# A change to a kernel

A Trainium2 kernel in raw Bass. Each change is traced through the code before it is run; then its result is given, and at the end why.

## The inputs

From the reference program:

~~~python
kernel_name = 'mk_perceiver_d2_seqx_r8_e969d4'
~~~

The reference program's inputs, by name, type and shape:

~~~text
x: float32 [16, 64, 256]
ctx_512: float32 [16, 128, 64]
L0_xattn_Wq: float32 [2048, 256]
L0_xattn_w_kc_q: float32 [16, 128, 192]
L0_xattn_w_kc_kv: float32 [16, 128, 64]
L0_xattn_W_qr: float32 [16, 192, 64]
L0_xattn_W_kr: float32 [16, 64, 64]
L0_xattn_Wo: float32 [256, 2048]
L0_attn_Wq: float32 [256, 256]
L0_attn_Wk: float32 [256, 256]
L0_attn_Wv: float32 [256, 256]
L0_attn_Wo: float32 [256, 256]
L0_ffn_SU_ug: float32 [256]
L0_ffn_SU_dp: float32 [1024]
L0_ffn_Wscale_ug: float32 [2048]
L0_ffn_Wscale_dp: float32 [256]
L0_ffn_W_up: float32 [1024, 256]
L0_ffn_W_gate: float32 [1024, 256]
L0_ffn_W_down: float32 [256, 1024]
L1_xattn_Wq: float32 [256, 256]
L1_xattn_Wkv_expand: float32 [512, 64]
L1_xattn_Wout: float32 [256, 256]
L1_attn_W_qkv: float32 [8192, 256]
L1_attn_W_z: float32 [4096, 256]
L1_attn_W_a: float32 [32, 256]
L1_attn_W_b: float32 [32, 256]
L1_attn_conv_w: float32 [8192, 4]
L1_attn_A_log: float32 [32]
L1_attn_dt_bias: float32 [32]
L1_attn_norm_w: float32 [128]
L1_attn_W_out: float32 [256, 4096]
L1_ffn_gate_w: float32 [32, 256]
L1_ffn_Wg: float32 [32, 96, 256]
L1_ffn_Wu: float32 [32, 96, 256]
L1_ffn_Wd: float32 [32, 256, 96]
~~~

## The kernel

This version passes the check below. Parts that the changes do not touch are left out, as marked.

~~~python
import numpy as np
import concourse.bass as bass
from concourse import mybir
from contextlib import ExitStack
F32 = mybir.dt.float32
ALU = mybir.AluOpType
ACT = mybir.ActivationFunctionType
AX = mybir.AxisListType
P = 128
B, S, D = 16, 64, 256
TILES = B * S // P
DC = D // P
# ... lines 13 to 19 left out
HK, HV, DK = 16, 32, 128
# ... lines 21 to 26 left out
def shape_constants():
# ... lines 28 to 42 left out
    had = np.array([[(-1.0) ** bin(a & b).count("1") for b in range(P)] for a in range(P)])
    put("had", had)
    put("nhad", -had)
# ... lines 46 to 83 left out
        bn = sb(root, "bn", [P, 4, 6])
# ... lines 85 to 99 left out
        def C(name, rows=P):
            o, n = CONST_AT[name]
            return con[0:rows, o:o + n]
# ... lines 103 to 122 left out
def phase1(nc, d, sb, semaphores, C, over, X, HT, PS, con, carrier, bn, mv, ve, rstd, hn, kvr, kvT, ctT, TTd, W2, weights, early, b1, q):
# ... lines 124 to 126 left out
    with ExitStack() as ctx:
# ... lines 128 to 151 left out
        with nc.Block() as block:
# ... lines 153 to 355 left out
            def _(v):
                def norm_stats(t):
# ... lines 358 to 363 left out
                    v.tensor_scalar(ve[:, p, :], mv[:, p, 1:2], 1e-5, None, ALU.add).then_inc(s["stats"], 1)
# ... lines 365 to 373 left out
                def rope(u, f):
# ... lines 375 to 386 left out
                    v.tensor_tensor(rot[:, f, 1, :], rc[:, f, :], rd[:, f, :], ALU.add).then_inc(done, 1)
# ... lines 388 to 391 left out
                    v.tensor_tensor(rot[:, f, 2, :], re[:, f, :], rf[:, f, :], ALU.add).then_inc(done, 1)
                def latent(k):
# ... lines 394 to 398 left out
                    if k == 2:
                        v.wait_ge(s["kvd"], 2)
                        v.tensor_tensor(kvT[:, :, :], kvT[:, :, :], cxr[:, :, :], ALU.add).then_inc(s["kv"], 1)
# ... lines 402 to 405 left out
                    if k == 5:
                        v.wait_ge(s["kvd"], 4)
                        v.tensor_tensor(kvr[:, :, :], kvr[:, :, :], cr[:, :, :], ALU.add).then_inc(s["kv"], 1)
                def butterfly(k):
# ... lines 410 to 419 left out
                    v.tensor_tensor(o0[:, :, 0, :], a0[:, :, 0, :], a0[:, :, 1, :], ALU.add).then_inc(s["prep"], 1)
# ... lines 421 to 437 left out
def phase2(nc, d, sb, semaphores, C, over, each, X, HT, PS, carrier, bn, mv, ve, rstd, hn, kvr, kvT, ctT, TTd, W2, weights, early, yA, acc, th, b1, q):
# ... lines 439 to 441 left out
    with ExitStack() as ctx:
# ... lines 443 to 479 left out
        with nc.Block() as block:
# ... lines 481 to 492 left out
            def _(pe):
                def fold_down():
                    for k in range(4):
                        mm = pe.matmul(PS[:, 4 + k, :], C("had"), dn[:, 2 * k:2 * k + 2, :], start=True, stop=True)
# ... lines 497 to 620 left out
                def hadamard(t):
                    p, n = at(t)
                    pe.wait_ge(s[f"hT{p}"], n * 4 + 2)
                    for c in range(DC):
                        pe.matmul(PS[:, 2 * p + 1, c * P:(c + 1) * P], C("had"), hT[:, p, 0, :], start=True, stop=False)
                        mm = pe.matmul(PS[:, 2 * p + 1, c * P:(c + 1) * P], C("nhad" if c else "had"), hT[:, p, 1, :],
# ... lines 627 to 801 left out
            def _(v):
# ... lines 803 to 810 left out
                def sums_x(t, b):
# ... lines 812 to 814 left out
                    v.tensor_reduce(r, probs_x(p, b), AX.X, ALU.add).then_inc(s[f"nr{p}"], 1)
                    v.wait_ge(s[f"nr{p}"], n * 8 + 2 * b + 1)
                    v.reciprocal(r, r).then_inc(s[f"nr{p}"], 1)
                def residual(t, q):
                    p, n = at(t)
                    v.wait_ge(s[f"out{p}"], n * 4 + q + 1)
                    v.tensor_tensor(X[:, t, :], X[:, t, :], bank(p, q % 2)[:, 0:D], ALU.add).then_inc(s[f"res{p}"], 1)
                def stats(t, q):
# ... lines 823 to 831 left out
                    v.tensor_scalar(ve[:, p, :], mv[:, p, 1:2], 1e-5, None, ALU.add).then_inc(s[f"stats{p}"], 1)
# ... lines 833 to 845 left out
                def mask_spread(t, a):
# ... lines 847 to 849 left out
                    v.tensor_tensor(x, both(p).rearrange("p (h s) -> p h s", s=S), over(C("tril" if a == 0 else "neg"), NH),
                                    ALU.mult if a == 0 else ALU.add).then_inc(sem, 1)
                    v.wait_ge(sem, at0 + 1)
                    v.tensor_reduce(mx[:, p, :], x, AX.X, ALU.max).then_inc(sem, 1)
                def sums(t, a):
# ... lines 855 to 857 left out
                    v.tensor_reduce(r, probs(p), AX.X, ALU.add).then_inc(sem, 1)
                    v.wait_ge(sem, at0 + 1)
                    v.reciprocal(r, r).then_inc(sem, 1)
                def w_conv(k):
                    for i in range(3):
# ... lines 863 to 868 left out
                        v.scalar_tensor_tensor(a0, p0, wc[:, 0, 4 * k + 2 - i:4 * k + 3 - i], a0, ALU.mult, ALU.add).then_inc(s["w_conv"], 1)
                def w_silu(k):
                    v.wait_ge(s["w_th"], k + 1)
                    v.scalar_tensor_tensor(yA[:, k, :], th[:, k % 2, :], 1.0, acc[:, k % 2, :], ALU.add, ALU.mult).then_inc(s["w_y"], 1)
                def glu(t, b):
# ... lines 874 to 876 left out
                    v.scalar_tensor_tensor(y, b2[:, p, b * 512:(b + 1) * 512], 1.0, bank(p, 1), ALU.add, ALU.mult).then_inc(s[f"fy{p}"], 1)
# ... lines 878 to 907 left out
def phase3(nc, d, sb, semaphores, C, over, each, X, HT, PS, carrier, early, yA, acc, th, bn, mv, ve, rstd, hn, wg0):
    TK = B * S
    with ExitStack() as ctx:
# ... lines 911 to 922 left out
        gm = sb(ctx, "gm", [P, 2, TILES, S])
# ... lines 924 to 931 left out
        z2 = sb(ctx, "z2", [P, TILES, 2, DK])
# ... lines 933 to 951 left out
        s = semaphores(ctx, "ab_mm ab_v ab_a ab_p ab_b ab_g ab_r win vin zin cin oin nin nws pj tap conv th y zz zt z2 u16 qq kk dg nr nm rr gj gm dps e ed et av pd "
                            "d1 sin sub d3 t16 x xs yy tu mt zs ct mss o us ms gz fz og0 og1 ogt ogs wo xa todd wof vt vc zero sx gin nst nrt nap", "p3_")
# ... lines 954 to 991 left out
        with nc.Block() as block:
# ... lines 993 to 1078 left out
            def _(pe):
                def project(h, q):
# ... lines 1081 to 1095 left out
                    elif h > 2:
                        pe.wait_ge(s["z2"], h * 4 + q - 5)
# ... lines 1098 to 1103 left out
                def project_z(j, m):
# ... lines 1105 to 1110 left out
                    elif j == 0:
                        pe.wait_ge(s["z2"], (1, 3)[m - 2])
                    elif j == LAST:
                        pe.wait_ge(s["z2"], j * 4 + max(0, m - 1))
                    elif m == 1 or m == 3:
                        pe.wait_ge(s["z2"], j * 4 + (m + 1) // 2)
# ... lines 1117 to 1124 left out
                def decay_sums(h):
                    for hv in range(2):
                        pe.wait_ge(s["gm"], h * 2 + hv + 1)
                        if hv == 0 and h == 1:
                            pe.wait_ge(s["e"], 2)
                            pe.wait_ge(s["z2"], 2)
# ... lines 1131 to 1134 left out
                        pe.matmul(PS[:, 6 + hv, :], C("after"), flat(gm[:, hv, :, :]), start=True, stop=True).then_inc(s["dps"], 1)
# ... lines 1136 to 1169 left out
                def cross(j):
                    pe.wait_ge(s["t16"], j * 64 + 64)
                    if j + 1 < HK:
                        pe.wait_ge(s["e"], j * 2 + 4)
                    else:
                        pe.wait_ge(s["xa"], j * 2 - 2)
                    for n in range(TILES):
                        for b in range(2):
                            for hv in range(2):
                                r, w = slice(64 * b, 64 * b + S), place(hv, b)
                                mm = pe.matmul(PS[w:w + S, 6 + hv, n * 2 * SUB:(n + 1) * 2 * SUB], AT[r, j % 2, hv, n, :],
                                               left(T[r, :, :, :])[:, hv * TILES + n, :, :], start=True, stop=True)
                    mm.then_inc(s["x"], 1)
                def grow(j):
                    pe.wait_ge(s["xs"], j * 3 + 2)
                    pe.wait_ge(s["u16"], j * 128 + 128)
                    for n in range(TILES):
                        for b in range(2):
                            for hv in range(2):
                                r, w = slice(64 * b, 64 * b + S), place(hv, b)
                                mm = pe.matmul(PS[r, 6 + hv, 256 + n * 2 * SUB:256 + (n + 1) * 2 * SUB], TT16[w:w + S, hv, n, :],
                                               Xs[w:w + S, hv * TILES + n, :], start=True, stop=True)
                    mm.then_inc(s["yy"], 1)
                def lower_cross(j):
                    pe.wait_ge(s["tu"], j + 1)
                    pe.wait_ge(s["todd"], j * 64 + 64)
                    for n in range(TILES):
                        for b in range(2):
                            for hv in range(2):
                                r, w = slice(64 * b, 64 * b + S), place(hv, b)
                                mm = pe.matmul(PS[w:w + S, 6 + hv, n * 2 * SUB:(n + 1) * 2 * SUB], AT[r, j % 2, hv, n, :], T[r, hv, n, 0:2 * SUB],
                                               start=True, stop=True)
                    mm.then_inc(s["x"], 1)
                def mix(j):
                    pe.wait_ge(s["pd"], j * 2 + 2)
                    if j == 0:
                        pe.wait_ge(s["z2"], 4)
                    if j + 1 < HK:
                        pe.wait_ge(s["dg"], j * 2 + 3)
                    else:
                        pe.wait_ge(s["ogs"], j * 2)
                    for n in range(TILES):
                        for b in range(2):
                            for hv in range(2):
                                r, w = slice(64 * b, 64 * b + S), place(hv, b)
                                mm = pe.matmul(PS[w:w + S, 4 + hv, n * S:(n + 1) * S], T[r, hv, n, :], PT[r, j % 2, hv, n, :],
                                               start=(n == 0), stop=(n == TILES - 1))
                    mm.then_inc(s["mt"], 2)
                def correct(j):
                    pe.wait_ge(s["xs"], j * 3 + 3)
                    pe.wait_ge(s["zs"], j + 1)
                    for n in range(TILES):
                        for b in range(2):
                            for hv in range(2):
                                w, m = place(hv, b), hv * TILES + n
                                mm = pe.matmul(PS[w:w + 2 * SUB, 4 + hv, n * S + 2 * SUB:(n + 1) * S], Xs[w:w + S, m, :], Zs[w:w + S, hv, n, :],
                                               start=False, stop=True, skip_group_check=True)
                    mm.then_inc(s["ct"], 1)
                def outs(j):
                    pe.wait_ge(s["mss"], j * 2 + 2)
                    pe.wait_ge(s["vc"], j * 2 + 2)
                    for n in range(TILES):
                        for b in range(2):
                            for hv in range(2):
                                w = slice(64 * b, 64 * b + S)
                                r = w if hv == 0 else slice(64 * (1 - b), 64 * (1 - b) + S)
                                mm = pe.matmul(PS[w, obank(hv) + n // 4, (n % 4) * P:(n % 4 + 1) * P], Ms[r, hv, n, :], V[r, hv, n, :],
                                               start=True, stop=True)
                                if n == TILES - 1 and b == 1:
                                    mm.then_inc(s["o"], 1)
                def turn_out(g, hv):
                    pe.wait_ge(s[f"og{hv}"], g + 1)
                    if hv == 1:
                        if g < LAST:
                            pe.wait_ge(s["vc"], g * 2 + 4)
                        else:
                            pe.wait_ge(s["xa"], g * 2 - 1)
                    b0 = 4 if hv == 0 else 2
                    for n in range(TILES):
                        mm = pe.transpose(PS[:, b0 + n // 4, (n % 4) * P:(n % 4 + 1) * P], dl[:, hv, n, :], C("ident"))
                    mm.then_inc(s["ogt"], 1)
                def project_out(g, m):
                    if m == 0:
                        pe.wait_ge(s["ogs"], g * 2 + 2)
                        pe.wait_ge(s["wof"], g + 1)
                        if g + 2 < HK:
                            pe.wait_ge(s["av"], g * 2 + 6)
                            pe.wait_ge(s["pd"], g * 2 + 6)
                    if m == 2 and g < LAST:
                        pe.wait_ge(s["gz"], g * 2 + 3)
                    if m == 2 and g == LAST:
                        pe.wait_ge(s["xa"], g * 2)
                    for w in range(2):
                        n = 2 * m + w
                        for hv in range(2):
                            mm = pe.matmul(PS[:, wbank(m), w * D:(w + 1) * D], ogT[:, hv, n * P:(n + 1) * P], wo[:, hv, :],
                                           start=(hv == 0), stop=(hv == 1))
                    if m % 2:
                        mm.then_inc(s["wo"], 1)
                def step(j):
                    h, g = j + 1, j - 1
                    project(h, 0)
                    project(h, 1)
                    turn_v(j, 1)
                    decay_sums(h)
# ... lines 1275 to 1285 stand in the diff
                    mix(j)
                    project_z(j, 0)
                    correct(j)
                    project(h, 7)
                    outs(j)
                    project_z(j, 1)
                    project_z(j, 2)
                    project_z(j, 3)
                    for m in range(4):
                        project_out(g, m)
                    turn_v(h, 0)
                def project_ab():
                    n = TILES - 1
                    for k in range(DC):
                        mm = pe.matmul(PS[:, 5, n * 2 * HV:(n + 1) * 2 * HV], HT[:, k, n * P:(n + 1) * P], wab[:, k, :],
                                       start=(k == 0), stop=(k == DC - 1))
                    mm.then_inc(s["ab_mm"], 1)
                project_ab()
                project(0, 1)
                project(0, 3)
                project(0, 5)
                decay_sums(0)
                scores(0)
                project(0, 6)
                project_z(0, 0)
                project(0, 7)
                project_z(0, 1)
                turn_v(0, 0)
                def first():
                    project(1, 0)
                    turn_v(0, 1)
                    project(1, 1)
                    project_z(0, 2)
                    decay_sums(1)
                    project(1, 2)
                    project_z(0, 3)
                    project(1, 3)
                    project(1, 4)
                    cross(0)
                    scores(1)
                    grow(0)
                    project(1, 5)
                    lower_cross(0)
                    mix(0)
                    project(1, 6)
                    correct(0)
                    project(1, 7)
                    outs(0)
                    turn_v(1, 0)
                def last():
                    j, g = LAST, LAST - 1
                    turn_v(j, 1)
                    project_z(j, 0)
                    turn_out(g, 0)
                    project_z(j, 1)
                    turn_out(g, 1)
                    cross(j)
                    project_z(j, 2)
                    grow(j)
                    project_out(g, 0)
                    lower_cross(j)
                    mix(j)
                    project_z(j, 3)
                    correct(j)
                    project_out(g, 1)
                    outs(j)
                    project_out(g, 2)
                    project_out(g, 3)
                first()
                for j in range(1, LAST):
                    step(j)
                last()
                turn_out(LAST, 0)
                turn_out(LAST, 1)
                for m in range(4):
                    project_out(LAST, m)
            @block.scalar
            def _(a):
                def tap(h, q):
                    c, f = q // 2, q % 2
                    if q == 0:
                        a.wait_ge(s["cin"], h * 16 + 16)
                    a.wait_ge(s["pj"], nth(h, q) + 1)
                    a.wait_ge(s["y"], nth(h, q) - 1)
                    a.activation(acc[:, flows(h, q), :], PS[:, qbank(h, q), :], ACT.Copy, scale=wc[:, h % 2, 4 * c + 3:4 * c + 4]).then_inc(s["tap"], 1)
                def tanh(h, q):
                    a.wait_ge(s["conv"], nth(h, q) * 3 + 3)
                    a.activation(th[:, flows(h, q), :], acc[:, flows(h, q), :], ACT.Tanh, scale=0.5).then_inc(s["th"], 1)
                def tanh_z(j, m):
                    a.wait_ge(s["zz"], j * 4 + m + 1)
                    if j * 4 + m >= 2:
                        a.wait_ge(s["z2"], j * 4 + m - 1)
                    a.activation(thz[:, m % 2, :], PS[:, zbank(j, m), :], ACT.Tanh, scale=0.5).then_inc(s["zt"], 1)
                def decays(h):
                    for hv in range(2):
                        a.wait_ge(s["dps"], h * 2 + hv + 1)
                        if hv == 0 and h > 0:
                            a.wait_ge(s["ed"], h * 2)
                        a.activation(E[:, hv, :, :], bank(6 + hv), ACT.Exp).then_inc(s["e"], 1)
                def keep_X(j):
                    a.wait_ge(s["x"], j * 2 + 1)
                    for c in range(2):
                        a.activation(Xs[:, :, c * SUB:(c + 1) * SUB].rearrange("p (h n) s -> p h n s", h=2),
                                     PS[:, 6:8, 0:256].rearrange("p h (n c s) -> p h n c s", c=2, s=SUB)[:, :, :, c, :], ACT.Copy,
                                     scale=C("rows")[:, c:c + 1]).then_inc(s["xs"], 1)
                def keep_lower(j):
                    a.wait_ge(s["x"], j * 2 + 2)
                    a.activation(flat2(Xs[:, :, :]).rearrange("p (h n) -> p h n", h=2), PS[:, 6:8, 0:256], ACT.Copy, scale=C("rows")[:, 2:3]).then_inc(s["xs"], 1)
                def keep_Z(j):
                    a.wait_ge(s["mt"], j * 2 + 2)
                    a.activation(matrices(Zs[:, :, :, :]), wide(4).rearrange("p (m s) -> p m s", s=S)[:, :, 2 * SUB:S],
                                 ACT.Copy).then_inc(s["zs"], 1)
                def square_o(j, hv):
                    a.wait_ge(s["o"], j * 2 + hv + 1)
                    if j > 0:
                        a.wait_ge(s["ms"], j * 4 - 3 + hv)
                    a.activation(so[:, hv, :], wide(obank(hv)), ACT.Square).then_inc(s["us"], 1)
                def keep_v(h, hv):
                    a.wait_ge(s["vt"], h * 2 + hv + 1)
                    if h > 0:
                        a.wait_ge(s["o"], h * 2 - 2 + hv + 1)
                    if hv == 0:
                        a.activation(flat(V[:, 0, :, :]), wide(2), ACT.Copy).then_inc(s["vc"], 1)
                    else:
                        a.activation(flat(V[64:P, 1, :, :]), wide(2)[0:64, :], ACT.Copy)
                        a.activation(flat(V[0:64, 1, :, :]), wide(2)[64:P, :], ACT.Copy).then_inc(s["vc"], 1)
                def swap_scale(h):
                    a.wait_ge(s["rr"], h * 7 + 5)
                    if h > 1:
                        a.wait_ge(s["mss"], h * 2 - 2)
                    a.activation(skx[64:P, h % 2, :], sk[0:64, h % 2, :], ACT.Copy)
                    a.activation(skx[0:64, h % 2, :], sk[64:P, h % 2, :], ACT.Copy).then_inc(s["sx"], 1)
                def scale_wo(g):
                    a.wait_ge(s["oin"], g * 16 + 16)
                    a.activation(wo[:, :, :], wo[:, :, :], ACT.Copy, scale=nw[:, :]).then_inc(s["wof"], 1)
                def keep_out(g, hv):
                    a.wait_ge(s["ogt"], g * 2 + hv + 1)
                    if g > 0:
                        a.wait_ge(s["wo"], g * 2)
                    a.activation(ogT[:, hv, :], wide(4 if hv == 0 else 2), ACT.Copy).then_inc(s["ogs"], 1)
                def step(j):
                    h, g = j + 1, j - 1
                    tap(h, 0)
                    tap(h, 1)
                    keep_v(j, 1)
                    tanh(h, 0)
                    tanh(h, 1)
                    tap(h, 2)
                    decays(h)
# ... lines 1435 to 1444 stand in the diff
                    keep_lower(j)
                    keep_Z(j)
                    tanh(h, 5)
                    tanh_z(j, 0)
                    tap(h, 7)
                    scale_wo(g)
                    tanh_z(j, 1)
                    square_o(j, 0)
                    tanh_z(j, 2)
                    square_o(j, 1)
                    tanh(h, 6)
                    tanh_z(j, 3)
                    swap_scale(h)
                    tanh(h, 7)
                    keep_v(h, 0)
                a.wait_ge(s["ab_v"], 2)
                a.activation(eb, bv, ACT.Exp).then_inc(s["ab_a"], 1)
                a.activation(al[:, :], al[:, :], ACT.Exp).then_inc(s["ab_a"], 1)
                tap(0, 1)
                a.activation(ea, av, ACT.Abs).then_inc(s["ab_a"], 1)
                a.wait_ge(s["ab_a"], 3)
                a.activation(ea, ea, ACT.Exp, scale=-1.0).then_inc(s["ab_a"], 1)
                a.wait_ge(s["ab_a"], 4)
                a.activation(ea, ea, ACT.Ln, bias=1.0).then_inc(s["ab_a"], 1)
                tap(0, 3)
                tanh(0, 1)
                tanh(0, 3)
                tap(0, 5)
                tanh(0, 5)
                decays(0)
                a.wait_ge(s["nin"], 16)
                a.activation(nw[:, :], nw[:, :], ACT.Copy, scale=DK ** -0.5 / 4).then_inc(s["nws"], 1)
                a.wait_ge(s["nws"], 1)
                tap(0, 6)
                tanh(0, 6)
                tanh_z(0, 0)
                tap(0, 7)
                tanh_z(0, 1)
                tanh(0, 7)
                keep_v(0, 0)
                swap_scale(0)
                def first():
                    tap(1, 0)
                    keep_v(0, 1)
                    tap(1, 1)
                    tanh(1, 0)
                    tanh_z(0, 2)
                    decays(1)
                    tap(1, 2)
                    tanh(1, 1)
                    tanh_z(0, 3)
                    tap(1, 3)
                    tanh(1, 2)
                    tap(1, 4)
                    tanh(1, 3)
                    keep_X(0)
                    tanh(1, 4)
                    tap(1, 5)
                    tanh(1, 5)
                    keep_lower(0)
                    keep_Z(0)
                    tap(1, 6)
                    tanh(1, 6)
                    swap_scale(1)
                    tap(1, 7)
                    tanh(1, 7)
                    for hv in range(2):
                        square_o(0, hv)
                    keep_v(1, 0)
                def last():
                    j, g = LAST, LAST - 1
                    keep_v(j, 1)
                    tanh_z(j, 0)
                    keep_out(g, 0)
                    tanh_z(j, 1)
                    keep_out(g, 1)
                    scale_wo(g)
                    keep_X(j)
                    tanh_z(j, 2)
                    keep_lower(j)
# ... lines 1525 to 1535 left out
            def _(g):
# ... lines 1537 to 1541 left out
                def decays(h):
                    if h > 0:
                        g.wait_ge(s["dps"], h * 2)
                    for hv in range(2):
                        g.wait_ge(s["gj"], h * 2 + 2)
                        g.tensor_tensor(gm[:, hv, :, :], over(C("upper"), TILES), each(gj[:, h % 2, :, hv], S), ALU.mult).then_inc(s["gm"], 1)
# ... lines 1548 to 1600 left out
                g.tensor_scalar(eb, eb, 1.0, None, ALU.add).then_inc(s["ab_b"], 1)
# ... lines 1602 to 1606 left out
                g.tensor_tensor(av, av, ea, ALU.add).then_inc(s["ab_p"], 1)
# ... lines 1608 to 1611 left out
                for hv in range(2):
                    g.wait_ge(s["gj"], 1)
                    g.tensor_tensor(gm[:, hv, :, :], over(C("upper"), TILES), each(gj[:, 0, :, hv], S), ALU.mult).then_inc(s["gm"], 1)
# ... lines 1615 to 1636 left out
                g.wait_ge(s["nst"], 9)
                g.tensor_tensor(rstd[:, :, 0], ve[:, :, 0], C("mhalf")[:, 0:4], ALU.pow).then_inc(s["nrt"], 1)
            @block.vector
            def _(v):
                def conv(h, q):
                    c, f = q // 2, q % 2
                    for k in range(3):
# ... lines 1644 to 1646 left out
                        if k == 0:
                            v.wait_ge(s["tap"], nth(h, q) + 1)
                        else:
                            v.wait_ge(s["conv"], nth(h, q) * 3 + k)
                        v.scalar_tensor_tensor(a0, p0, wc[:, h % 2, 4 * c + 2 - k:4 * c + 3 - k], a0, ALU.mult, ALU.add).then_inc(s["conv"], 1)
                def silu(h, q):
                    c, f = q // 2, q % 2
                    v.wait_ge(s["th"], nth(h, q) + 1)
                    if h > 0:
                        if q == 0:
                            v.wait_ge(s["kk"], h)
                        if q == 4 or q == 6:
                            v.wait_ge(s["vt"], h * 2 - 1 + (q - 4) // 2)
                    k = flows(h, q)
                    v.scalar_tensor_tensor((yA, yB)[f][:, c, :], th[:, k, :], 1.0, acc[:, k, :],
                                           ALU.add, ALU.mult).then_inc(s["y"], 1)
                def silu_z(j, m):
                    v.wait_ge(s["zt"], j * 4 + m + 1)
                    if m == 0 and j > 0:
                        v.wait_ge(s["gz"], j * 2)
                    v.scalar_tensor_tensor(z2[:, 2 * m:2 * m + 2, :, :].rearrange("p n h c -> p (n h c)"), thz[:, m % 2, :], 1.0,
                                           PS[:, zbank(j, m), :], ALU.add, ALU.mult).then_inc(s["z2"], 1)
                def norms(h):
                    v.wait_ge(s["qq"], h + 1)
                    v.tensor_tensor(dg[:, 1, :, :], bank(4), over(C("eye"), TILES), ALU.mult).then_inc(s["dg"], 1)
                    v.wait_ge(s["kk"], h + 1)
                    v.tensor_tensor(dg[:, 0, :, :], pairs(0), over(C("eye"), TILES), ALU.mult).then_inc(s["dg"], 1)
                    if h > 0:
                        v.wait_ge(s["rr"], h * 7)
                    v.wait_ge(s["dg"], h * 2 + 2)
                    v.tensor_reduce(nm[:, :], matrices(dg[:, :, :, :]), AX.X, ALU.add).then_inc(s["nr"], 1)
                    v.wait_ge(s["nr"], h + 1)
                    v.tensor_scalar(nm[:, :], nm[:, :], 4e-12, None, ALU.max).then_inc(s["nm"], 1)
                def make_A(h, hv):
                    v.wait_ge(s["kk"], h + 1)
                    if h > 1:
                        v.wait_ge(s["mt"], h * 2 - 2)
                    v.wait_ge(s["ed"], h * 2 + hv + 1)
                    v.tensor_tensor(AT[:, h % 2, hv, :, :], pairs(0), Ed[:, hv, :, :], ALU.mult).then_inc(s["av"], 1)
                def make_P(h, hv):
                    v.wait_ge(s["et"], h * 2 + hv + 1)
                    v.tensor_tensor(PT[:, h % 2, hv, :, :], pairs(1), Et[:, hv, :, :], ALU.mult).then_inc(s["pd"], 1)
                def update(j):
                    v.wait_ge(s["yy"], j + 1)
                    t = T[:, :, :, :].rearrange("p h n (a c s) -> p h n a c s", a=2, c=2)[:, :, :, :, 0, :].rearrange("p h n a s -> p h (n a) s")
                    v.tensor_tensor(t, t, PS[:, 6:8, 256:512].rearrange("p h (m s) -> p h m s", s=SUB), ALU.subtract).then_inc(s["tu"], 1)
                def keep_M(j, hv):
                    v.wait_ge(s["ct"], j + 1)
                    if hv == 1:
                        v.wait_ge(s["sx"], j + 1)
                    scale = (sk, skx)[hv]
                    v.tensor_tensor(Ms[:, hv, :, :], bank(4 + hv), each(scale[:, j % 2, :], S), ALU.mult).then_inc(s["mss"], 1)
                def residual(g, m):
                    v.wait_ge(s["wo"], g * 2 + m + 1)
                    v.tensor_tensor(X[:, 4 * m:4 * m + 4, :], X[:, 4 * m:4 * m + 4, :],
                                    PS[:, wbank(2 * m):wbank(2 * m) + 2, :].rearrange("p k (w c) -> p (k w) c", w=2), ALU.add).then_inc(s["xa"], 1)
                def sum_o(j, hv):
                    v.wait_ge(s["us"], j * 2 + hv + 1)
                    if hv == 0 and j > 0:
                        v.wait_ge(s["fz"], j * 2)
                        v.wait_ge(s["og1"], j)
                    v.tensor_reduce(ms[:, hv, :], so[:, hv, :].rearrange("p (n c) -> p n c", c=DK), AX.X, ALU.add).then_inc(s["ms"], 1)
                def gate(j, hv):
                    v.wait_ge(s["us"], j * 2 + hv + 1)
                    v.wait_ge(s["z2"], j * 4 + 4)
                    v.tensor_tensor(dl[:, hv, :, :], wide(obank(hv)).rearrange("p (n c) -> p n c", c=DK),
                                    z2[:, :, hv, :], ALU.mult).then_inc(s["gz"], 1)
                def level(j):
                    v.wait_ge(s["ms"], j * 4 + 2)
                    v.tensor_tensor(ms[:, :, :], ms[:, :, :], over(r2[:, j % 2, TILES:2 * TILES], 2), ALU.mult).then_inc(s["ms"], 1)
                    v.wait_ge(s["ms"], j * 4 + 3)
                    v.tensor_scalar(ms[:, :, :], ms[:, :, :], 1.0 / (4 * DK * DK), 1e-6, ALU.mult, ALU.add).then_inc(s["ms"], 1)
                def step(j):
                    h, g = j + 1, j - 1
                    conv(h, 0)
                    conv(h, 1)
                    silu(h, 0)
                    silu(h, 1)
                    conv(h, 2)
                    conv(h, 3)
# ... lines 1727 to 1734 stand in the diff
                    make_A(h, 0)
                    make_A(h, 1)
                    for hv in range(2):
                        keep_M(j, hv)
                    silu(h, 5)
                    silu_z(j, 0)
                    conv(h, 7)
                    make_P(h, 0)
                    make_P(h, 1)
                    silu_z(j, 1)
                    sum_o(j, 0)
                    silu_z(j, 2)
                    silu_z(j, 3)
                    gate(j, 1)
                    sum_o(j, 1)
                    level(j)
                    silu(h, 6)
                    if g >= 0:
                        residual(g, 0)
                        residual(g, 1)
                    silu(h, 7)
                    gate(j, 0)
                ps = PS[:, 5, :].rearrange("p (n h) -> p n h", n=TILES)
                v.wait_ge(s["ab_mm"], 1)
                v.tensor_tensor(av, ps[:, :, 0:HV], over(dtb[:, :], TILES), ALU.add).then_inc(s["ab_v"], 1)
                v.tensor_scalar(bv, ps[:, :, HV:2 * HV], -1.0, 80.0, ALU.mult, ALU.min).then_inc(s["ab_v"], 1)
                conv(0, 1)
                conv(0, 3)
                silu(0, 1)
                silu(0, 3)
                v.wait_ge(s["ab_b"], 1)
                v.reciprocal(ga[:, :, HV:2 * HV], eb).then_inc(s["ab_r"], 1)
                conv(0, 5)
                norms(0)
                silu(0, 5)
                conv(0, 6)
                for hv in range(2):
                    make_A(0, hv)
                silu(0, 6)
                for hv in range(2):
                    make_P(0, hv)
                silu_z(0, 0)
                conv(0, 7)
                silu_z(0, 1)
                silu(0, 7)
                def first():
                    conv(1, 0)
                    conv(1, 1)
                    silu(1, 0)
                    silu_z(0, 2)
                    conv(1, 2)
                    silu(1, 1)
                    silu_z(0, 3)
                    conv(1, 3)
                    silu(1, 2)
                    silu(1, 3)
                    conv(1, 4)
                    norms(1)
                    update(0)
                    silu(1, 4)
                    conv(1, 5)
                    silu(1, 5)
                    make_A(1, 0)
                    make_A(1, 1)
                    conv(1, 6)
                    silu(1, 6)
                    make_P(1, 0)
                    make_P(1, 1)
                    for hv in range(2):
                        keep_M(0, hv)
                    conv(1, 7)
                    silu(1, 7)
                    gate(0, 1)
                    sum_o(0, 0)
                    sum_o(0, 1)
                    level(0)
                    gate(0, 0)
                def last():
                    j, g = LAST, LAST - 1
                    silu_z(j, 0)
                    silu_z(j, 1)
                    update(j)
                    silu_z(j, 2)
                    silu_z(j, 3)
                    for hv in range(2):
                        keep_M(j, hv)
                    residual(g, 0)
                    for hv in range(2):
                        sum_o(j, hv)
                    level(j)
                    gate(j, 1)
                    gate(j, 0)
                    v.wait_ge(s["fz"], j * 2 + 2)
                    v.wait_ge(s["gz"], j * 2 + 2)
                    v.tensor_tensor(dl[:, 1, :, :], dl[:, 1, :, :], each(ms[:, 1, :], DK), ALU.mult).then_inc(s["og1"], 1)
                    residual(g, 1)
                def keep_second_out():
                    v.wait_ge(s["ogt"], LAST * 2 + 2)
                    v.wait_ge(s["wo"], LAST * 2)
                    v.tensor_copy(ogT[:, 1, :], wide(2)).then_inc(s["ogs"], 1)
                def stats(t):
                    v.bn_stats(bn[:, t, :], X[:, t, :]).then_inc(s["nst"], 1)
# ... lines 1837 to 1842 stand in the diff
                last()
                keep_second_out()
                residual(LAST, 0)
                v.wait_ge(s["xa"], LAST * 2 + 1)
                for t in range(4):
                    stats(t)
                v.wait_ge(s["nst"], 8)
                v.tensor_scalar(ve[:, :, 0], mv[:, :, 1], 1e-5, None, ALU.add).then_inc(s["nst"], 1)
                residual(LAST, 1)
                v.wait_ge(s["nrt"], 1)
                for t in range(4):
                    v.tensor_scalar(hn[:, t, :], X[:, t, :], mv[:, t, 0:1], rstd[:, t, :], ALU.subtract, ALU.mult)
def phase4(nc, d, sb, semaphores, C, over, each, X, HT, PS, carrier, bn, mv, ve, rstd, hn, wg0, out):
    HALF = TILES // 2
    N = HALF * P
    STREAM = 2 * MC
    LAG, RING = 6, 8
    REP = P // NE
    TURN, LOGIT, WEIGHT = 8, 10, 14
    with ExitStack() as ctx:
        wr = sb(ctx, "w_router", [P, DC, NE])
        wgu = sb(ctx, "wgu", [P, MC - PIECE, DC, 2, P])
        wd = sb(ctx, "wd", [P, MC, D])
        th = sb(ctx, "th4", [P, 2, N])
        act = sb(ctx, "act", [P, RING, N])
        WB = sb(ctx, "WB", [P, 2, N])
        lg = sb(ctx, "lg", [P, HALF, NE])
        lm = sb(ctx, "lm", [P, HALF])
        tot = sb(ctx, "tot", [P, HALF])
        top = sb(ctx, "top", [P, HALF, TOPK])
        rep = sb(ctx, "rep", [P, HALF, NE])
        rw = sb(ctx, "rw", [P, HALF, NE])
        rw4 = sb(ctx, "rw4", [P, HALF, NE, REP])
        s = semaphores(ctx, "wsm wdn0 wdn1 " + "".join(f"wup{c} " for c in range(1, MC // PIECE))
                            + "stats root norm turned hT lgt rt le gu th y aw wt wb dn dt res stored", "p4_")
        def acc(t):
            return PS[:, HALF + t, :]
        def turned(f, t):
            return acc(t)[:, 0:D] if f == 0 else PS[:, t // 2 * 2, t % 2 * D:(t % 2 + 1) * D]
        def logits(f):
            return PS[:, HALF:2 * HALF, D:D + NE] if f == 0 else PS[:, 2, 0:HALF * NE].rearrange("p (t e) -> p t e", t=HALF)
        def weights(f):
            return PS[:, HALF:2 * HALF, 320:320 + P] if f == 0 else PS[:, 2, :].rearrange("p (t n) -> p t n", t=HALF)
        with nc.Block() as block:
            @block.sync
            def _(sp):
                o = out.rearrange("(n b) s c -> (b s) n c", b=2)
                def store(a, b):
                    sp.wait_ge(s["res"], b)
                    sp.dma_start(o[:, a:b, :], X[:, a:b, :]).then_inc(s["stored"], 16)
                sp.dma_start(wr[:, :, :], d["moe_gate"]).then_inc(s["wsm"], 16)
                for c in range(1, MC // PIECE):
                    m = slice(c * PIECE, (c + 1) * PIECE)
                    sp.dma_start(wgu[:, (c - 1) * PIECE:c * PIECE, :, :, :], d["moe_gu"][:, m, :, :, :]).then_inc(s[f"wup{c}"], 16)
                    if c < 3:
                        m = slice((c - 1) * MC // 2, c * MC // 2)
                        sp.dma_start(wd[:, m, :], d["moe_d"][:, m, :]).then_inc(s[f"wdn{c - 1}"], 16)
                store(0, HALF)
                store(HALF, HALF + 2)
                store(HALF + 2, TILES)
                sp.wait_ge(s["stored"], 48)
            @block.tensor
            def _(pe):
                def turn(f, t):
                    if f == 1:
                        pe.wait_ge(s["norm"], (t + 2) % HALF + 1)
                        pe.wait_ge(s["y"], 2 * TURN + (2 if t < 2 else 0))
                    for c in range(DC):
                        mm = pe.transpose(turned(f, t)[:, c * P:(c + 1) * P], hn[:, t, c * P:(c + 1) * P], C("ident"))
                    mm.then_inc(s["turned"], 1)
                def route(f):
                    if f == 0:
                        pe.wait_ge(s["wsm"], 16)
                    else:
                        pe.wait_ge(s["y"], 2 * LOGIT)
                    pe.wait_ge(s["hT"], (f + 1) * HALF)
                    for t in range(HALF):
                        n = f * HALF + t
                        for k in range(DC):
                            mm = pe.matmul(logits(f)[:, t, :], HT[:, k, n * P:(n + 1) * P], wr[:, k, :], start=(k == 0), stop=(k == DC - 1))
# ... lines 1923 to 2023 left out
            def _(v):
# ... lines 2025 to 2029 left out
                def variance():
                    v.wait_ge(s["stats"], 8)
                    v.tensor_scalar(ve[:, :, 0], mv[:, :, 1], 1e-5, None, ALU.add).then_inc(s["stats"], 1)
# ... lines 2033 to 2042 left out
                def choose(f):
# ... lines 2044 to 2053 left out
                    v.tensor_reduce(tot[:, :], top[:, :, :], AX.X, ALU.add).then_inc(rt, 1)
# ... lines 2055 to 2063 left out
                def glu(i):
# ... lines 2065 to 2068 left out
                    v.scalar_tensor_tensor(y, th[:, i % 2, :], 1.0, PS[:, 2 * (i % 2), :], ALU.add, ALU.mult).then_inc(s["y"], 1)
# ... lines 2070 to 2076 left out
                def residual(f, t):
                    x = X[:, f * HALF + t, :]
                    v.wait_ge(s["dt"], f * HALF + t + 1)
                    v.tensor_tensor(x, x, acc(t)[:, 0:D], ALU.add).then_inc(s["res"], 1)
# ... lines 2081 to 2166 left out
~~~

## The check

Each version is built for the chip and then run in the instruction-level simulator with its race detector on. The run must end, and the outputs must be finite and agree with the reference within bounds. A version can fail by a data race, a semaphore race, a deadlock, NaN or inf, wrong values, a read of memory that it has not written, or a refusal by the build. The simulator fills memory that was never written with NaN and refuses most reads of bytes that still belong to an earlier tile. The race detector takes semaphore waits and drains, with what follows from them, as order. Queue order serves between TensorE's matmuls and transposes, except in the row-tile case below; on another engine it does not order a compute instruction's write after an earlier compute instruction's read, whatever the distance. It also counts as data races, when nothing orders them, two engines on one PSUM bank and 32-partition quadrant, reads included; two matmuls from different row tiles of one tiling mode into one bank and quadrant; and two Pool instructions in which different Q7 cores both read or both write the same 16 partitions, the cores being counted from each operand's start partition. A wait on an engine's compute instruction covers its earlier compute instructions. Most reads of SBUF or PSUM bytes last written under another tensor's name are refused, padding included.

## Change 1, to the kernel above

~~~diff
--- before.py
+++ after.py
@@ -1275,11 +1275,11 @@
                     project(h, 2)
                     project(h, 3)
                     turn_out(g, 0)
+                    cross(j)
                     turn_out(g, 1)
                     project(h, 4)
-                    cross(j)
+                    grow(j)
                     scores(h)
-                    grow(j)
                     project(h, 5)
                     project(h, 6)
                     lower_cross(j)
@@ -1435,10 +1435,10 @@
                     tap(h, 3)
                     keep_out(g, 0)
                     tanh(h, 2)
+                    keep_X(j)
                     tanh(h, 3)
                     tap(h, 4)
                     keep_out(g, 1)
-                    keep_X(j)
                     tanh(h, 4)
                     tap(h, 5)
                     tap(h, 6)
@@ -1727,8 +1727,8 @@
                     silu(h, 2)
                     silu(h, 3)
                     conv(h, 4)
+                    update(j)
                     norms(h)
-                    update(j)
                     silu(h, 4)
                     conv(h, 5)
                     conv(h, 6)
@@ -1837,6 +1837,8 @@
                     v.wait_ge(s["nst"], 2 * t + 1)
                     v.memset(carrier[:, :], 0.0)
                     v.bn_aggr(mv[:, t, :], bn[:, t, :]).then_inc(s["nst"], 1)
+                v.wait_ge(s["gm"], 2)
+                v.tensor_tensor_scan(z2[:, 7, 0, :], C("had").rearrange("p n -> p n"), C("nhad"), 0.0, ALU.add, ALU.mult).then_inc(s["nst"],1)
                 first()
                 for j in range(1, LAST):
                     step(j)
~~~

### Trace

1. The diff, hunk by hunk.
 - PE `step`: `cross(j)` moves ahead of `turn_out(g, 1)`, and `grow(j)` ahead of `scores(h)`. PSUM banks 6/7 and 2/3; semaphores `x`, `yy`, `ogt`.
 - ScalarE `step`: `keep_X(j)` moves ahead of `tanh(h, 3)`, `tap(h, 4)` and `keep_out(g, 1)`. It touches `Xs`, `xs`.
 - VectorE `step`: `update(j)` moves ahead of `norms(h)`. It touches `T`, banks 6/7 cols 256:512, `tu`, `dg`, `nm`.
 - VectorE before `first()`: a wait on `gm` for 2, and a `tensor_tensor_scan` into `z2[:, 7, 0, :]` that increments `nst`.

2. Does the PE and ScalarE order still move at j=1 (h=2, g=0)? `cross(1)` waits `t16` 128 and `e` 6. `decays(2)` on ScalarE raises `e` to 6 and stands before `keep_X(1)`. `keep_X` waits `x` 3, which is `cross(1)`, now earlier on PE. `turn_out(0, 1)` waits `og1` 1 and `vc` 4; `keep_v(1, 1)` supplies the fourth `vc` near the top of ScalarE's step. `grow(1)` waits `xs` 5, given by `keep_X(1)`. No printed wait closes a cycle. At j=7 the form is the same: `e` 18, `xs` 23. The producers of `t16` and `u16` and the body of `scores` are left out.

3. Does the VectorE swap close a cycle? `update(1)` waits `yy` 2, and `grow(1)` now precedes `scores(2)`, so the order matches `norms(2)` waiting on `qq` 3. `grow` needs `keep_X`, which is ahead of `tanh(h, 3)`. `silu(h, 3)` precedes `update` and needs only that `tanh`; `conv(h, 4)` needs `tap(h, 4)`, thus `project(h, 4)`, which PE issues before `grow`. The printed lines go forward.

4. Does `cross` or `grow` clash in PSUM with its new neighbours? `turn_out(g, 1)` writes banks 2 and 3, `cross` banks 6 and 7. `keep_X` reads cols 0:256 of 6/7; `grow` waits on `xs` for it, so reader and writer stay apart. The hand-over from `decays` reads to `cross` is the `e` wait. Closed by those waits.

5. Is the scan legal? Output [P,128] fp32 in SBUF, inputs `had` and `nhad`, both [P,128] in `con` from partition 0, so one start quadrant. `rearrange("p n -> p n")` changes nothing. The recurrence is s = (h + s)(-h) = -1 - h·s, so |s| is at most 128: finite. The constants serve PE in phase 2 already. `gm` reaches 2 from the Pool's two products for head 0, which wait on nothing of the later VectorE stream in printed lines.

6. Do the scan's bytes harm `z2`? `silu_z(0, 3)` writes tiles 6:8, over tile 7, before any `gate(0, ·)`, which waits `z2` 4. Between scan and overwrite, `conv(1, 0)` waits on its own `conv` increments, and such a wait covers earlier VectorE instructions. The write after write is ordered.

7. What of the increment on `nst`? Before the change, `stats(t)` does `bn_stats` +1 then waits `2 * t + 1`, then `bn_aggr` +1. Counts: t=0 gives 1, wait 1, then 2; t=3 gives 7, wait 7, then 8. The variance waits 8 and makes 9; the Pool waits 9 for `ve`.

8. After the change `nst` is 1 before `first()`. At t=0 `wait_ge(nst, 1)` already holds before `bn_stats(0)` finishes, and `bn_aggr` reads `bn[:, 0, :]`. The `memset` between touches `carrier` and carries no wait. The Trainium skill on VectorE says that the pipeline drain does not make a same-engine read after write safe, and the check takes only waits and drains as order. At t=2 the count before `bn_stats` is 5 and the wait is for 5: the same hole. At t=3 it is 7 against 7.

9. The variance waits 8, met by `bn_stats(3)` (1+7), not by `bn_aggr(3)` (now 9), so `mv[:, 3, 1]` is read unordered. The Pool's `g.wait_ge(s["nst"], 9)` is met by `bn_aggr(3)`, while `tensor_scalar(ve[:, :, 0], ...)` makes 10. So the Pool's `pow` reads `ve` with nothing ordering VectorE's write: a cross-engine race too.

10. Is it a semaphore race instead? All `nst` increments come from VectorE in one sequence, and `residual`'s wait before the stats follows much waited VectorE work, so the scan's increment is settled. The waits are met by a definite increment, just one too early.

11. Weighing: the reorderings close on printed waits; the surplus `nst` increment leaves `bn`, `mv` and `ve` unordered on every schedule, first at `bn_aggr(0)` in the tail of phase 3. Forecast: a data race is reported.

Verdict before the run: it fails with a data race (chance of passing: 3 in 100).

### Result

The version failed with a data race.

~~~text
RaceCondition: Single-core race (core 0)
READ(bn) without proper synchronization with prior op WRITE(bn) which is DVE instruction #1483, but this READ is only synchronized with DVE instructions through #1482.
Prior Instruction I-15858 : DVE BNStats wait:S[p3_xa]>=31 out=[dt.float32@bn_set:[[24, 128], [1, 6]]] in=[dt.float32@X_set:[[2048, 128], [1, 256]]]  update:S[p3_nst]++1
Current Instruction I-15861 : DVE BNStatsAggregate out=[dt.float32@mv_set:[[8, 128], [1, 2]]] in=[dt.float32@bn_set:[[24, 128], [1, 6]]]  update:S[p3_nst]++1
~~~

## Trying a fix

Step 8 found this. BNStats #1483, carrying `p3_xa` >= 31, is `bn_stats(0)`; BNStatsAggregate reads `bn` covered only through #1482. The scan's surplus `nst` increment is the fault. Dropping it restores every count, including the 8 and 9 of step 9; no wait needs the scan's own increment.

~~~diff
--- before.py
+++ after.py
@@ -1839,5 +1839,5 @@
                     v.bn_aggr(mv[:, t, :], bn[:, t, :]).then_inc(s["nst"], 1)
                 v.wait_ge(s["gm"], 2)
-                v.tensor_tensor_scan(z2[:, 7, 0, :], C("had").rearrange("p n -> p n"), C("nhad"), 0.0, ALU.add, ALU.mult).then_inc(s["nst"],1)
+                v.tensor_tensor_scan(z2[:, 7, 0, :], C("had").rearrange("p n -> p n"), C("nhad"), 0.0, ALU.add, ALU.mult)
                 first()
                 for j in range(1, LAST):
~~~

With `nst` at 0 before `stats(0)`, the waits for 1, 3, 5 and 7 again need each `bn_stats`, 8 needs the last `bn_aggr`, and 9 needs `ve`. The scan now signals nothing, but the `conv` waits in `conv(1, 0)` cover it before `silu_z(0, 3)` overwrites its bytes. The run had already reached the tail of phase 3, which speaks for the reorderings. A fault in phase 4 is the small remaining risk. Chance of passing: 93 in 100.

The patched version passed the check.

The run confirms that the surplus `nst` increment was the fault, and passes the reorderings on all three engines and the scan together in the simulator; none was tested alone, and the patched version was not run on a chip. The patch cures the fault. The scan, its `gm` wait and all swaps stay; it gives up only the scan's own signal. Raising the waits to `2 * t + 2`, 9 and the Pool's 10 is another place to mend, which was not run.

## Why change 1 failed

The rule comes from the message and the check: only waits and drains order a VectorE read after a write, and an absolute wait gives that order only if the count cannot reach it without the producer. In the passing kernel `nst` stood at 0 before `bn_stats(0)`, so each wait needed the write that it guards.

On a chip (not run) the same order is missing. The Trainium skill on VectorE says that the drain does not make a same-engine read after write safe, though one intervening DVE op removed the stale read in its measurement, and a `memset` stands between here. The Pool is exposed more plainly: its wait for 9 is met by `bn_aggr(3)`, so `pow` can read `ve` before the variance is written.

The trace in hindsight. The forecast was right, by the right cause. Step 8 decided it, and the message names the pair at its first wait. The arithmetic of steps 8 and 9 holds when recounted. Step 9's second fault, the Pool's early read of `ve`, has the same source and is absent from the patched version. The pass of the patched version settles the reorderings of steps 2 to 4 and the scan of steps 5 and 6 for the simulator, taken together. Steps 2 and 3 rested partly on left-out producers of `t16` and `u16` and the body of `scores`.

To carry over. When an added instruction increments an existing semaphore, recount every later absolute wait on that semaphore: one surplus increment lets each wait pass one producer early, on the same engine and on others.
